# Four attention layers, each followed by a mixture-of-experts feed-forward block

A Trainium2 kernel in raw Bass, and a series of changes to it. Each change is traced through the code, then its result is given.

`Attention` builds one list of slots per step: S (scores), N (normalise), T (transpose), A (times values), Z and Y (output projections), and F (projections for the next batch). PE, vector, scalar and Pool all walk that list through `rounds`, each doing its own part of a slot, with batch s in step s, late slots for batch s - 1 and F slots for batch s + 1. PSUM banks pass between engines by counts: the producer's last matmul increments `filled[k]`, the reader increments `taken[k]`, and `use` and `before` compute the counts to wait for. The Trainium skill's page "TensorE: Matmul & The Clock Gate" states that matmuls complete in program order, so a wait on that last increment covers every earlier PE read. `va`, `va8`, `qT`, `kM` and `oT` have two buffers chosen by batch parity, while `pr` and `pT` have one buffer per group.

## The inputs

The reference program's inputs, by name, type and shape:

~~~text
x: float32 [8, 128, 128]
ctx_1024: float32 [8, 77, 128]
mask_BxSxS2_ik0: int32 [8, 128, 77]
mask_BxS2_if1: int32 [8, 77]
g_xattn: float32 [4]
g_ffn: float32 [4]
L0_xattn_Wq: float32 [128, 1024]
L0_xattn_Wk: float32 [128, 1024]
L0_xattn_Wv: float32 [128, 1024]
L0_xattn_Wo: float32 [1024, 128]
L0_ffn_w_router: float32 [8, 128]
L0_ffn_w_gate: float32 [256, 128]
L0_ffn_w_down: float32 [8, 128, 256]
L1_xattn_w_kv: float32 [128, 2048]
L1_xattn_w_q: float32 [128, 1024]
L1_xattn_w_out1: float32 [1024, 128]
L1_xattn_w_out2: float32 [128, 128]
L1_xattn_gamma: float32 [128]
L1_ffn_Wg: float32 [128, 8]
L1_ffn_bg: float32 [8]
L1_ffn_W1: float32 [8, 128, 256]
L1_ffn_b1: float32 [8, 256]
L1_ffn_W2: float32 [8, 256, 128]
L1_ffn_b2: float32 [8, 128]
L2_xattn_w_sim: float32 [384]
L2_xattn_b_sim: float32 [1]
L2_xattn_W_qv: float32 [512, 128]
L2_xattn_b_qv: float32 [128]
L2_ffn_gate_w: float32 [8, 128]
L2_ffn_gate_b: float32 [8]
L2_ffn_w1: float32 [8, 128, 512]
L2_ffn_b1: float32 [8, 512]
L2_ffn_w2: float32 [8, 512, 128]
L2_ffn_b2: float32 [8, 128]
L3_xattn_Wq: float32 [128, 128]
L3_xattn_Wk: float32 [128, 128]
L3_xattn_Wv: float32 [128, 128]
L3_xattn_Wo: float32 [128, 128]
L3_ffn_Wr: float32 [128, 8]
L3_ffn_br: float32 [8]
L3_ffn_ln_g: float32 [128]
L3_ffn_ln_b: float32 [128]
L3_ffn_W1: float32 [8, 128, 512]
L3_ffn_b1: float32 [8, 512]
L3_ffn_W2: float32 [8, 512, 128]
L3_ffn_b2: float32 [8, 128]
~~~

## The kernel

This version passes the check below. Parts that the changes do not touch are left out, as marked.

~~~python
from contextlib import ExitStack
import concourse.bass as bass
from concourse import mybir
F32 = mybir.dt.float32
I32 = mybir.dt.int32
ALU = mybir.AluOpType
ACT = mybir.ActivationFunctionType
AX_X = mybir.AxisListType.X
B = 8
S = 128
D = 128
K = 77
H = 16
G = 4
NG = H // G
E = 8
HALF = 4 * S
UNITS = 2 * E
CAPACITY = 160
NEG = -1.0e30
EPS = 1e-5
LAYERS = 4
class Chain:
    def __init__(self, eng, sem):
        self.eng, self.sem, self.base, self.n = eng, sem, 0, 0
    def at(self, base):
        self.base, self.n = base, 0
    def __call__(self, instruction):
        instruction.then_inc(self.sem, 1)
        self.n += 1
        self.eng.wait_ge(self.sem, self.base + self.n)
def positive(value):
    return not isinstance(value, int) or value > 0
class Attention:
    BANK = {"S": (0,), "T": (1,), "A": (2,), "Z": (3,), "Y": (3,), "F": (4, 5, 6, 7)}
    PROJECTED = BANK["F"]
    def __init__(self, fills, dh, scale, masked, hidden, lag, spread, start):
        self.fills, self.dh, self.scale, self.masked = fills, dh, scale, masked
        self.wide = dh == 64
        self.slots = []
        left = list(range(len(fills)))
        late = {}
        def due(kind, n, group, ticks, place):
            tick = group + ticks
            late.setdefault((tick % NG, place), []).append((kind, n, tick // NG))
        for g in range(NG):
            due("N", g, g, lag - 1, 1)
            due("T", g, g, lag, 2)
            if self.wide:
                due("A", g, g, lag + 1, 4)
        if self.wide:
            if hidden:
                due("Z", 0, 3, lag + 2, 1)
            due("Y", 0, 3, lag + 2, 5)
        else:
            due("A", 0, 3, lag + 1, 1)
            due("Y", 0, 3, lag + 1, 5)
        for tick in range(NG):
            self.slots.append(("S", tick, 0))
            for place in range(1, 6):
                self.slots += late.get((tick, place), [])
                if place in (1, 3, 5):
                    n = (spread[tick] + (5 - place) // 2) // 3
                    self.slots += [("F", left.pop(0), -1) for _ in range(n)]
        assert not left and max(s[2] for s in self.slots) == 1
        self.start = list(start)
        self.first = [sum(self.bank(("F", f)) == k for f in range(len(fills))) for k in range(8)]
        self.each = [sum(self.bank(s) == k for s in self.slots) for k in range(8)]
    def bank(self, slot):
        return None if slot[0] == "N" else self.BANK[slot[0]][slot[1] % len(self.BANK[slot[0]])]
    def there(self, slot, step):
        return not isinstance(step, int) or 0 <= step - slot[2] < B
    def before(self, bank, step):
        base = self.start[bank] + self.first[bank]
        if isinstance(step, int):
            return base + sum(self.bank(s) == bank and self.there(s, e) for e in range(step) for s in self.slots)
        one = self.before(bank, 1)
        return (step - 1) * self.each[bank] + one
    def use(self, kind, n, b):
        slot = next(s for s in self.slots if s[:2] == (kind, n))
        step, bank = b + slot[2], self.bank(slot)
        if isinstance(step, int) and step < 0:
            return bank, self.start[bank] + sum(self.bank(("F", f)) == bank for f in range(n))
        earlier = [s for s in self.slots[:self.slots.index(slot)] if self.bank(s) == bank and self.there(s, step)]
        return bank, self.before(bank, step) + len(earlier)
    def end(self):
        return [self.before(k, B + 1) for k in range(8)]
PROJECTIONS = {
    0: [("q", 0), ("qs", 0), ("k", 0), ("ks", 0), ("q", 1), ("qs", 1), ("k", 1), ("ks", 1), ("v", 0), ("v", 1)],
    1: [("q", 0), ("k", 0), ("q", 1), ("k", 1), ("v", 0), ("v", 1)],
    3: [("qk", 0), ("v", 0)],
}
SPREAD = {0: (3, 3, 2, 2), 1: (2, 1, 1, 2), 3: (1, 0, 0, 1)}
HIDDEN_BLOCKS = {0: 2, 1: 2, 2: 4, 3: 4}
SHARED = 0
def build(nc, A, out):
    ctx = ExitStack()
    with ctx:
        def sb(name, shape, dt=F32):
            return ctx.enter_context(nc.sbuf_tensor(name, shape, dt))
        sems = {}
        def sem(name):
            if name not in sems:
                sems[name] = ctx.enter_context(nc.semaphore(name))
            return sems[name]
        P = [ctx.enter_context(nc.psum_tensor(f"bank{i}", [128, 512], F32)) for i in range(8)]
        x = sb("x", [S, B, D])
        xn = sb("xn", [S, B, D])
        xnT = sb("xnT", [D, B, S])
        cx = sb("cx", [K, B, D])
        cxT = sb("cxT", [D, B, K])
        ident = sb("ident", [128, 128])
        ones = sb("ones", [128, 128])
        upper = sb("upper", [128, 128])
        gates = sb("gates", [128, 8])
        tg = sb("tg", [128, 8])
        half = sb("half", [128, 8])
        stats = sb("stats", [128, B, 6])
        mv = sb("mv", [128, B, 2])
        ve = sb("ve", [128, B])
        rstd = sb("rstd", [128, B])
        w = {}
        for n in ("L0q", "L0qs", "L0k", "L0ks", "L0v", "L0o", "L1q", "L1k", "L1v", "L1o"):
            w[n] = sb(n, [D, H * 64])
        for n in ("L1o2", "L3q", "L3k", "L3v", "L3o"):
            w[n] = sb(n, [D, D])
        gamma = sb("gamma", [128, D])
        cos = sb("cos", [128, S])
        sin = sb("sin", [128, S])
        headmask = sb("headmask", [128, H])
        maskI = sb("maskI", [S, B, K], I32)
        bias0 = sb("bias0", [S, B, K])
        validI = sb("validI", [128, B, K], I32)
        bias3 = sb("bias3", [S, B, K])
        causal = sb("causal", [S, K])
        wsim = sb("wsim", [D, 3])
        bsim = sb("bsim", [128, 1])
        wqv = sb("wqv", [D, 4, D])
        bqv = sb("bqv", [1, D])
        qT = [sb(f"qT{j}", [128, 8, S]) for j in range(2)]
        kM = [sb(f"kM{j}", [128, H, K]) for j in range(2)]
        va = [sb(f"va{j}", [K, H * 64]) for j in range(2)]
        va8 = [sb(f"va8{j}", [K, H * (D + 8)]) for j in range(2)]
        cb = [sb(f"cb{j}", [D, K]) for j in range(2)]
        k3 = sb("k3", [128, K])
        rope = [sb(f"rope{j}", [128, 2, 4, S]) for j in range(2)]
        sc = sb("sc", [S, NG, G, K])
        pr = sb("pr", [S, NG, G, K])
        pT = [sb(f"pT{g}", [K, G, S]) for g in range(NG)]
        mx = sb("mx", [S, NG, G])
        rc = sb("rc", [S, NG, G])
        oT = [sb(f"oT{j}", [128, 8, S]) for j in range(2)]
        zT = sb("zT", [D, S])
        yb = sb("yb", [S, B, D])
        wr = {n: sb(f"wr{n}", [D, E]) for n in range(4)}
        br = {n: sb(f"br{n}", [128, E]) for n in (1, 2, 3)}
        b2 = {n: sb(f"b2{n}", [E, D]) for n in (1, 2, 3)}
        wg = sb("wg", [D, 2 * 128])
        NB = {0: 2, 1: 2, 2: 4, 3: 4}
        row = {0: 2 * D, 1: 256 + 2 * D + 2, 2: 512 + 4 * D + 4, 3: 512 + 4 * D + 4}
        we = {n: [sb(f"we{n}{j}", [128, row[n]]) for j in range(2)] for n in range(4)}
        hT = [sb(f"hT{j}", [128, 4, HALF]) for j in range(2)]
        lng = sb("lng", [D, 2])
        small = {n: sb(f"r_{n}", [128, B, E]) for n in
                 ("L", "L2", "ex", "eq", "one1", "one2", "pri", "cb", "m")}
        col = {n: sb(f"c_{n}", [128, B]) for n in ("m1", "m2", "z", "rz", "km", "s")}
        combT = sb("combT", [E, B, S])
        c3 = sc[:, 0:2, :, :].rearrange("p a b k -> p (a b) k")
        c2 = sc[:, 2:4, :, :].rearrange("p a b k -> p (a b) k")
        aT = [sb(f"aT{j}", [K, S]) for j in range(2)]
        fq = qT[1]
        fm = yb
        fc = qT[0]
        sim = pr[:, 0:2, :, :].rearrange("p a b k -> p (a b) k")
        m8 = sb("m8", [S, B])
        nm8 = sb("nm8", [S, B])
        z8 = sb("z8", [S, B])
        mT = sb("mT", [B, S])
        row1 = sb("row1", [B, 4])
        bT = sb("bT", [S, B])
        hc = sb("hc", [D, B])
        filled = [sem(f"filled{i}") for i in range(8)]
        taken = [sem(f"taken{i}") for i in range(8)]
        uses, count, attn, ffn = {}, [0] * 8, {}, {}
        def plan_use(key, bank):
            uses[key] = (bank, count[bank])
            count[bank] += 1
        for b in range(B):
            plan_use(("cx", b), b)
        for n in range(4):
            for c_ in range(2):
                plan_use(("turn", f"a{n}", c_), 6 + c_)
            if n == 2:
                for b in range(B):
                    plan_use(("sim", b), b % 2)
                    plan_use(("aT", b), 2 + b % 2)
                    plan_use(("hq", b), 4 + b % 2)
                plan_use("mT", 6)
                plan_use("bT", 7)
                plan_use("hc", 6)
                for b in range(B):
                    plan_use(("feat", b), 6 + b % 2)
            else:
                attn[n] = Attention(PROJECTIONS[n], 8 if n == 3 else 64, 8.0 ** -0.5 if n == 3 else 64.0 ** -0.5,
                                    n != 1, n == 1, 2, SPREAD[n], count)
                count[:] = attn[n].end()
            for c_ in range(2):
                plan_use(("turn", f"f{n}", c_), 6 + c_)
            plan_use(("logits", n), 6)
            if n == 3:
                for c_ in range(2):
                    plan_use(("turn", "i3", c_), 6 + c_)
            if n == SHARED:
                plan_use("rank", 7)
            else:
                plan_use(("combT", n, 0), 6)
                plan_use(("combT", n, 1), 7)
            ffn[n] = list(count)
            if n == SHARED:
                for k in range(4):
                    count[k] += 1
            else:
                for k in range(4):
                    count[k] += UNITS if HIDDEN_BLOCKS[n] == 4 else UNITS // 2
            count[4] += UNITS // 2
            count[5] += UNITS // 2
            if n != SHARED:
                plan_use(("b2", n, 0), 4)
                plan_use(("b2", n, 1), 5)
        def hidden_use(n, i, q, nb):
            if HIDDEN_BLOCKS[n] == 4:
                return nb, 4 * i + (ffn[n][nb] + q)
            bank = 2 * (q % 2) + nb
            return bank, 2 * i + (ffn[n][bank] + q // 2)
        def out_use(n, i, q):
            return 4 + q % 2, 2 * i + (ffn[n][4 + q % 2] + q // 2)
        def fill(pe, use):
            if positive(use[1]):
                pe.wait_ge(taken[use[0]], use[1])
            return P[use[0]]
        def read(eng, use):
            eng.wait_ge(filled[use[0]], use[1] + 1)
            return P[use[0]]
        def after(eng, use):
            eng.wait_ge(taken[use[0]], use[1] + 1)
        block = ctx.enter_context(nc.Block())
        def bc(ap, shape):
            return ap.to_broadcast(shape)
        loads = {}
        def loaded(eng, group):
            eng.wait_ge(sem("ld_" + group), loads[group])
        def row_of(ap):
            return ap.rearrange("(a n) -> a n", a=1)
        def all_rows(ap, n):
            return row_of(ap).to_broadcast([128, n])
        plan = []
        def want(group, dst, src):
            plan.append((group, dst, src))
            loads[group] = loads.get(group, 0) + 16
        want("x", x[:, :, :], A["x"].rearrange("b t d -> t b d"))
        want("cx", cx[:, :, :], A["ctx_1024"].rearrange("b t d -> t b d"))
        want("gates", gates[:, 0:4], all_rows(A["g_xattn"], 4))
        want("gates", gates[:, 4:8], all_rows(A["g_ffn"], 4))
        want("w0", w["L0v"][:, :], A["L0_xattn_Wv"])
        want("w0", w["L0q"][:, :], A["L0_xattn_Wq"])
        want("w0", w["L0qs"][:, :], A["L0_xattn_Wq_swapped"])
        want("w0", w["L0k"][:, :], A["L0_xattn_Wk"])
        want("w0", w["L0ks"][:, :], A["L0_xattn_Wk_swapped"])
        want("cos", cos[:, :], A["rope_cos"])
        want("cos", sin[:, :], A["rope_sin"])
        want("mask", maskI[:, :, :], A["mask_BxSxS2_ik0"].rearrange("b q k -> q b k"))
        want("wo0", w["L0o"][:, :].rearrange("p (n d) -> p n d", d=D), A["L0_xattn_Wo"].rearrange("(n p) d -> p n d", p=128))
        want("f0", wr[0][:, :], A["L0_ffn_w_router"])
        want("f0", wg[:, :], A["L0_ffn_w_gate"])
        for j in range(2):
            want(f"e0{j}", we[0][j][:, :], A["L0_experts"][j])
        want("w1", w["L1v"][:, :], A["L1_xattn_w_kv"][:, H * 64:])
        want("w1", w["L1q"][:, :], A["L1_xattn_w_q"])
        want("w1", w["L1k"][:, :], A["L1_xattn_w_kv"][:, 0:H * 64])
        want("w1", w["L1o"][:, :].rearrange("p (n d) -> p n d", d=D), A["L1_xattn_w_out1"].rearrange("(n p) d -> p n d", p=128))
        want("w1", w["L1o2"][:, :], A["L1_xattn_w_out2"])
        want("w1", gamma[:, :], all_rows(A["L1_xattn_gamma"], D))
# ... lines 283 to 315 left out
            after(sp, uses["b2", 3, 1])
            sp.dma_start(out.rearrange("b t d -> t b d"), x[:, :, :]).then_inc(sem("stored"), 16)
            sp.wait_ge(sem("stored"), 16)
        def one(tile, b):
            return tile[:, bass.ds(b, 1), :].rearrange("p a n -> p (a n)")
        LN = {name: i for i, name in enumerate(("a0", "f0", "a1", "y1", "f1", "a2", "f2", "a3", "f3", "i3"))}
        def normalise(v, c, st, src, dst):
            for t in range(B):
                c(v.bn_stats(stats[:, t, :], src[:, t, :]))
                c(v.bn_aggr(mv[:, t, :], stats[:, t, :]))
            v.tensor_scalar(ve[:, :], mv[:, :, 1], EPS, None, ALU.add).then_inc(sem("ln_var"), 1)
            v.wait_ge(sem("ln_rstd"), LN[st] + 1)
            for t in range(B):
                v.tensor_scalar(dst[:, t, :], src[:, t, :], mv[:, t, 0:1], rstd[:, t:t + 1], ALU.subtract, ALU.mult)\
                 .then_inc(sem("ln_out"), 1)
        def root(g, st):
            g.wait_ge(sem("ln_var"), LN[st] + 1)
            g.tensor_tensor(rstd[:, :], ve[:, :], half[:, :], ALU.pow).then_inc(sem("ln_rstd"), 1)
        def turn_tensor(pe, st, src):
            for c_ in range(2):
                bank = fill(pe, uses["turn", st, c_])
                for t in range(4):
                    pe.wait_ge(sem("ln_out"), B * LN[st] + 4 * c_ + t + 1)
                    last = nc.tensor.transpose(bank[:, t * S:(t + 1) * S], src[:, 4 * c_ + t, :], ident[:, :])
                last.then_inc(filled[6 + c_], 1)
        def turn_scalar(a, st, dst):
            for c_ in range(2):
                bank = read(a, uses["turn", st, c_])
                if st == "i3":
                    nc.scalar.activation(dst[:, 4 * c_:4 * c_ + 4, :], bank[:, :].rearrange("p (t s) -> p t s", t=4),
                                         ACT.Identity, bias=lng[:, 1:2], scale=lng[:, 0:1]).then_inc(taken[6 + c_], 1)
                else:
                    nc.scalar.activation(dst[:, 4 * c_:4 * c_ + 4, :], bank[:, :].rearrange("p (t s) -> p t s", t=4),
                                         ACT.Copy).then_inc(taken[6 + c_], 1)
        def turned(eng, st):
            after(eng, uses["turn", st, 0])
            after(eng, uses["turn", st, 1])
        def rounds(eng, m, project, work):
            def step(s, parity):
                for slot in m.slots:
                    if m.there(slot, s):
                        kind, n, late = slot
                        if kind == "F":
                            project(s + 1, 1 - parity, n)
                        else:
                            work(kind, n, s - late, (parity + late) % 2)
            for f in range(len(m.fills)):
                project(0, 0, f)
            for s in (0, 1):
                step(s, s % 2)
            with eng.Fori(1, B // 2 - 1) as i:
                for j in range(2):
                    step(2 * i + j, j)
            for s in range(B - 2, B + 1):
                step(s, s % 2)
        def mha_tensor(pe, n):
            m = attn[n]
            def project(b, j, f):
                kind, part = m.fills[f]
                use = m.use("F", f, b)
                bank = fill(pe, use)
                xb, cxb = one(xnT, b), one(cxT, b)
                if kind == "v":
                    pe.wait_ge(sem(f"cb{n}"), b + 1)
                    width = 512 if m.wide else D
                    last = nc.tensor.matmul(bank[0:K, 0:width], cb[j][:, :], w[f"L{n}v"][:, part * 512:part * 512 + width],
                                            start=True, stop=True)
                elif kind == "qk":
                    nc.tensor.matmul(bank[:, 0:S], w["L3q"][:, :], xb, start=True, stop=True)
                    last = nc.tensor.matmul(bank[:, S:S + K], w["L3k"][:, :], cxb, start=True, stop=True)
                else:
                    rhs, width = (xb, S) if kind[0] == "q" else (cxb, K)
                    for i in range(4):
                        o = part * 512 + i * 128
                        last = nc.tensor.matmul(bank[:, i * width:(i + 1) * width], w[f"L{n}{kind}"][:, o:o + 128], rhs,
                                                start=True, stop=True)
                last.then_inc(filled[use[0]], 1)
            def projected(pe, b, values):
                for k in m.PROJECTED:
                    last = [f for f, (kind, _) in enumerate(m.fills) if (kind == "v") == values and m.bank(("F", f)) == k]
                    if last:
                        after(pe, m.use("F", last[-1], b))
            def work(kind, g, b, j):
                if kind != "N":
                    use = m.use(kind, g, b)
                    bank = fill(pe, use)
                    if kind == "A" and g == 0:
                        projected(pe, b, True)
                    if kind == "S":
                        if g == 0:
                            projected(pe, b, False)
                            if n == 0:
                                pe.wait_ge(sem("roped"), 6 * b + 6)
                            elif n == 1:
                                pe.wait_ge(sem("k_low"), 2 * b + 2)
                            else:
                                pe.wait_ge(sem("k_spread"), b + 1)
                        if m.wide:
                            for i in range(2):
                                h = G * g + 2 * i
                                last = nc.tensor.matmul(bank[:, 2 * i * K:2 * (i + 1) * K], qT[j][:, h // 2, :],
                                                        kM[j][:, h:h + 2, :], start=True, stop=True)
                        else:
                            last = nc.tensor.matmul(bank[:, 0:G * K], qT[j][:, 0, :], kM[j][:, G * g:G * g + G, :],
                                                    start=True, stop=True)
                    elif kind == "T":
                        pe.wait_ge(sem(f"weights{n}"), NG * b + (g + 1))
                        for i in range(G):
                            last = nc.tensor.transpose(bank[0:K, i * S:(i + 1) * S], pr[:, g, i, :], ident[:, :])
                    elif kind == "A" and m.wide:
                        after(pe, m.use("T", g, b))
                        for i in range(2):
                            h = G * g + 2 * i
                            last = nc.tensor.matmul(bank[:, 2 * i * S:2 * (i + 1) * S], va[j][:, h * 64:(h + 2) * 64],
                                                    pT[g][:, 2 * i:2 * i + 2, :], start=True, stop=True)
                    elif kind == "A":
                        after(pe, m.use("T", NG - 1, b))
                        for h in range(H):
                            last = nc.tensor.matmul(bank[:, 0:S], va8[j][:, h * D:(h + 1) * D], pT[h // G][:, h % G, :],
                                                    start=h == 0, stop=h == H - 1)
                    elif kind == "Z":
                        after(pe, m.use("A", NG - 1, b))
                        for i in range(8):
                            last = nc.tensor.matmul(bank[:, 0:S], w["L1o"][:, i * D:(i + 1) * D], oT[j][:, i, :],
                                                    start=i == 0, stop=i == 7)
                    elif n == 1:
                        last = nc.tensor.matmul(bank[:, 0:D], zT[:, :], w["L1o2"][:, :], start=True, stop=True)
                    else:
                        if n == 0:
                            loaded(pe, "wo0")
                        after(pe, m.use("A", NG - 1 if m.wide else 0, b))
                        blocks = 8 if m.wide else 1
                        for i in range(blocks):
                            last = nc.tensor.matmul(bank[:, 0:D], oT[j][:, i, :], w[f"L{n}o"][:, i * D:(i + 1) * D],
                                                    start=i == 0, stop=i == blocks - 1)
                    last.then_inc(filled[use[0]], 1)
            loaded(pe, f"w{n}")
            turned(pe, f"a{n}")
            if n == 0:
                for b in range(B):
                    after(pe, uses["cx", b])
            rounds(pe, m, project, work)
        def mha_vector(v, n):
            m = attn[n]
            def project(b, j, f):
                kind, part = m.fills[f]
                use = m.use("F", f, b)
                if f == 0:
                    if positive(b):
                        for k in m.PROJECTED:
                            v.wait_ge(filled[k], m.before(k, b - 1))
                    v.tensor_scalar(cb[j][:, :], one(cxT, b), 1.0, None, ALU.mult).then_inc(sem(f"cb{n}"), 1)
                if n == 0 and kind != "v":
                    is_k, is_swapped = kind[0] == "k", kind.endswith("s")
                    pair, width = 2 * part + is_k, K if is_k else S
                    if not is_swapped:
                        done = 6 * b + {0: -2, 1: 0, 2: 1, 3: 3}[pair]
                        if positive(done):
                            v.wait_ge(sem("roped"), done)
                    bank = read(v, use)
                    table = (sin if is_swapped else cos)[:, 0:width].unsqueeze(1).to_broadcast([128, 4, width])
                    v.tensor_tensor(rope[pair % 2][:, int(is_swapped), :, 0:width],
                                    bank[:, 0:4 * width].rearrange("p (n t) -> p n t", n=4), table, ALU.mult)\
                     .then_inc(taken[use[0]], 1)
                if n == 1 and kind == "k":
                    bank = read(v, use)
                    for e, done in ((0, sem("k_low")), (1, taken[use[0]])):
                        p_ = slice(64 * e, 64 * e + 64)
                        v.tensor_copy(kM[j][p_, 8 * part + e:8 * part + 8:2, :],
                                      bank[p_, 0:4 * K].rearrange("p (n t) -> p n t", n=4)).then_inc(done, 1)
            def work(kind, g, b, j):
                if kind != "N":
                    use = m.use(kind, g, b)
                    if kind == "S":
                        raw = read(v, use)[:, 0:G * K].rearrange("p (h k) -> p h k", h=G)
                        if m.masked:
                            bias = (bias0 if n == 0 else bias3)[:, bass.ds(b, 1), :].to_broadcast([S, G, K])
                            v.tensor_tensor(sc[:, g, :, :], raw, bias, ALU.add).then_inc(taken[use[0]], 1)
                            after(v, use)
                            raw = sc[:, g, :, :]
                        v.tensor_reduce(mx[:, g, :], raw, AX_X, ALU.max).then_inc(sem(f"max{n}"), 1)
                        v.wait_ge(sem(f"max{n}"), NG * b + (g + 1))
                        v.tensor_tensor(sc[:, g, :, :], raw, mx[:, g, :].unsqueeze(2).to_broadcast([S, G, K]), ALU.subtract)\
                         .then_inc(sem("shifted3" if n == 3 else "shifted0") if m.masked else taken[use[0]], 1)
                    if kind == "Y":
                        bank = read(v, use)
                        if n == 1:
                            v.tensor_copy(one(yb, b), bank[:, 0:D]).then_inc(taken[use[0]], 1)
                        else:
                            v.scalar_tensor_tensor(one(x, b), bank[:, 0:D], tg[:, n:n + 1], one(x, b), ALU.mult, ALU.add)\
                             .then_inc(taken[use[0]], 1)
                else:
                    v.wait_ge(sem(f"probs{n}"), NG * b + (g + 1))
                    v.tensor_reduce(mx[:, g, :], pr[:, g, :, :], AX_X, ALU.add).then_inc(sem(f"sum{n}"), 1)
                    v.wait_ge(sem(f"sum{n}"), NG * b + (g + 1))
                    v.reciprocal(rc[:, g, :], mx[:, g, :]).then_inc(sem(f"inverse{n}"), 1)
                    v.wait_ge(sem(f"inverse{n}"), NG * b + (g + 1))
                    v.tensor_tensor(pr[:, g, :, :], pr[:, g, :, :], rc[:, g, :].unsqueeze(2).to_broadcast([S, G, K]), ALU.mult)\
                     .then_inc(sem(f"weights{n}"), 1)
            rounds(v, m, project, work)
            after(v, m.use("Y", 0, B - 1))
        def mha_scalar(a, n):
            m = attn[n]
            def project(b, j, f):
                kind, part = m.fills[f]
                use = m.use("F", f, b)
                if kind == "v":
# ... lines 523 to 526 left out
                    else:
                        nc.scalar.activation(va8[j][:, :].rearrange("p (h e) -> p h e", h=H)[:, :, 0:8], bank[0:K, 0:D].rearrange("p (h d) -> p h d", h=H), ACT.Copy)\
                          .then_inc(taken[use[0]], 1)
                if n == 1 and kind == "q":
                    bank = read(a, use)
                    nc.scalar.activation(qT[j][:, 4 * part:4 * part + 4, :], bank[:, :].rearrange("p (n t) -> p n t", n=4),
# ... lines 533 to 539 left out
            def work(kind, g, b, j):
                if kind != "N":
                    use = m.use(kind, g, b)
                    if kind == "S":
                        if m.masked:
                            a.wait_ge(sem("shifted3" if n == 3 else "shifted0"), NG * b + (g + 1))
                        else:
                            after(a, use)
                        nc.scalar.activation(pr[:, g, :, :], sc[:, g, :, :], ACT.Exp, scale=m.scale).then_inc(sem(f"probs{n}"), 1)
                    if kind == "T":
                        bank = read(a, use)
                        nc.scalar.activation(pT[g][:, :, :], bank[0:K, :].rearrange("p (h t) -> p h t", h=G), ACT.Copy)\
                          .then_inc(taken[use[0]], 1)
                    if kind == "A":
                        bank = read(a, use)
                        if m.wide:
                            for e in range(2):
                                p_ = slice(64 * e, 64 * e + 64)
                                last = nc.scalar.activation(oT[j][p_, 2 * g:2 * g + 2, :],
                                                            bank[p_, :].rearrange("p (i e t) -> p i e t", i=2, e=2)[:, :, e, :], ACT.Copy)
                        else:
                            last = nc.scalar.activation(oT[j][:, 0, :], bank[:, 0:S], ACT.Copy)
                        last.then_inc(taken[use[0]], 1)
                    if kind == "Z":
                        bank = read(a, use)
                        nc.scalar.activation(zT[:, :], bank[:, 0:S], ACT.Relu).then_inc(taken[use[0]], 1)
            rounds(a, m, project, work)
        def mha_pool(g_, n):
            m = attn[n]
            def project(b, j, f):
                kind, part = m.fills[f]
                use = m.use("F", f, b)
                if n == 0 and kind.endswith("s"):
                    is_k = kind[0] == "k"
                    pair, width = 2 * part + is_k, K if is_k else S
# ... lines 575 to 597 left out
        def coat_tensor(pe):
# ... lines 599 to 601 left out
            for b in range(B):
                bank = fill(pe, uses["sim", b])
                nc.tensor.matmul(bank[:, 0:K], xnT[:, b, :], c3[:, b, :], start=True, stop=False)
                nc.tensor.matmul(bank[:, 0:K], ones[:, :], c2[:, b, :], start=False, stop=True).then_inc(filled[b % 2], 1)
                if b:
                    coat_turn(pe, b - 1)
# ... lines 608 to 616 left out
            for b in range(B):
                last = nc.tensor.matmul(bank[:, b:b + 1], xn[:, b, :], bT[:, b:b + 1], start=True, stop=True)
            last.then_inc(filled[6], 1)
            for b in range(B):
                bank = fill(pe, uses["feat", b])
                pe.wait_ge(sem("by_bar"), b + 1)
                for i, feature in enumerate((xnT, fq, fm, fc)):
                    nc.tensor.matmul(bank[:, 0:D], feature[:, b, :], wqv[:, i, :], start=i == 0, stop=False)
                nc.tensor.matmul(bank[:, 0:D], ones[0:1, :], bqv[:, :], start=False, stop=True).then_inc(filled[6 + b % 2], 1)
        def coat_turn(pe, b):
            bank = fill(pe, uses["aT", b])
            pe.wait_ge(sem("a_weights"), b + 1)
            nc.tensor.transpose(bank[0:K, 0:S], sim[:, b, :], ident[:, :]).then_inc(filled[2 + b % 2], 1)
            bank = fill(pe, uses["hq", b])
            after(pe, uses["aT", b])
            nc.tensor.matmul(bank[:, 0:S], cx[:, b, :], aT[b % 2][:, :], start=True, stop=True).then_inc(filled[4 + b % 2], 1)
        def coat_scalar(a):
            for b in range(B):
                a.wait_ge(sem("largest_neg"), b + 1)
                nc.scalar.activation(sim[:, b, :], sim[:, b, :], ACT.Exp, bias=nm8[:, b:b + 1], accum_out=z8[:, b:b + 1])\
                  .then_inc(sem("a_exp"), 1)
                if b:
                    coat_take(a, b - 1)
            coat_take(a, B - 1)
            a.wait_ge(sem("row_max"), 1)
            nc.scalar.activation(mT[:, :], mT[:, :], ACT.Exp, bias=row1[:, 0:1], accum_out=row1[:, 1:2]).then_inc(sem("row_exp"), 1)
        def coat_take(a, b):
            bank = read(a, uses["aT", b])
            nc.scalar.activation(aT[b % 2][:, :], bank[0:K, 0:S], ACT.Copy).then_inc(taken[2 + b % 2], 1)
        def coat_vector(v, c):
# ... lines 647 to 649 left out
            def features(b):
                bank = read(v, uses["hq", b])
                c(v.tensor_copy(fq[:, b, :], bank[:, 0:S]))
                v.tensor_tensor(fm[:, b, :], bank[:, 0:S], xnT[:, b, :], ALU.mult).then_inc(taken[4 + b % 2], 1)
            def weights(b):
                v.wait_ge(sem("a_exp"), b + 1)
                c(v.reciprocal(col["rz"][:, b:b + 1], z8[:, b:b + 1]))
                v.tensor_scalar(sim[:, b, :], sim[:, b, :], col["rz"][:, b:b + 1], None, ALU.mult).then_inc(sem("a_weights"), 1)
# ... lines 658 to 673 left out
            after(v, uses["mT"])
            v.tensor_reduce(row1[:, 0:1], mT[:, :], AX_X, ALU.max, negate=True).then_inc(sem("row_max"), 1)
            v.wait_ge(sem("row_exp"), 1)
            c(v.reciprocal(row1[:, 2:3], row1[:, 1:2]))
# ... lines 678 to 691 left out
        def ffn_loop(eng, unit):
            with eng.Fori(0, E // 2 - 1) as i:
                for q in range(4):
                    unit(i, q)
            for q in range(4):
                unit(E // 2 - 1, q)
        def ffn_tensor(pe, n):
# ... lines 699 to 701 left out
            def hidden(i, q):
                j = q // 2
                if n != SHARED and q % 2 == 0:
                    pe.wait_ge(sem(f"ld_e{n}{j}"), 16 * i + 16)
                weights = wg if n == SHARED else we[n][j]
                for nb in range(blocks):
                    use = hidden_use(n, i, q, nb)
                    bank = fill(pe, use)
                    nc.tensor.matmul(bank[:, :], weights[:, nb * 128:(nb + 1) * 128], src[:, 4 * (q % 2):4 * (q % 2) + 4, :],
                                     start=True, stop=True).then_inc(filled[use[0]], 1)
            def outputs(i, q):
                j, c_ = q // 2, q % 2
                offset = 0 if n == SHARED else width
                if n == SHARED and c_ == 0:
                    pe.wait_ge(sem(f"ld_e{n}{j}"), 16 * i + 16)
                use = out_use(n, i, q)
# ... lines 718 to 729 left out
            def unit(i, q):
                if n != SHARED:
                    if q < 3:
                        hidden(i, q + 1)
                    elif not isinstance(i, int):
                        hidden(i + 1, 0)
                outputs(i, q)
# ... lines 737 to 739 left out
            for t in range(B):
                last = nc.tensor.matmul(bank[:, t * E:(t + 1) * E], xnT[:, t, :], wr[n][:, :], start=True, stop=True)
            last.then_inc(filled[6], 1)
            if n == 3:
# ... lines 744 to 746 left out
            if n == SHARED:
                hidden(0, 1)
                pe.wait_ge(sem("chosen"), 1)
                bank = fill(pe, uses["rank"])
                nc.tensor.matmul(bank[:, 0:E], upper[:, :], small["m"][:, 0, :], start=True, stop=True)
                nc.tensor.matmul(bank[:, E:B * E], upper[:, :], small["m"][:, 1:B, :], start=True, stop=False)
                for t in range(B - 2, -1, -1):
                    later = B - 1 - t
                    last = nc.tensor.matmul(bank[:, (t + 1) * E:B * E], ones[:, :],
                                            small["m"][:, t:t + 1, :].to_broadcast([128, later, E]),
                                            start=False, stop=t == 0, skip_group_check=t > 0)
                last.then_inc(filled[7], 1)
            ffn_loop(pe, unit)
            if n != SHARED:
# ... lines 761 to 767 left out
                for c_ in range(2):
                    bank = fill(pe, uses["b2", n, c_])
                    after(pe, uses["combT", n, c_])
                    for t in range(4):
                        last = nc.tensor.matmul(bank[:, t * D:(t + 1) * D], combT[:, 4 * c_ + t, :], b2[n][:, :],
                                                start=True, stop=True)
                    last.then_inc(filled[4 + c_], 1)
        def ffn_scalar(a, n):
            blocks = HIDDEN_BLOCKS[n]
            func = {0: ACT.Silu, 1: ACT.Relu, 2: ACT.Gelu, 3: ACT.Relu}[n]
            def hidden(i, q):
                for nb in range(blocks):
                    use = hidden_use(n, i, q, nb)
                    bank = read(a, use)
                    if n == SHARED:
                        nc.scalar.activation(hT[q % 2][:, nb, :], bank[:, :], func).then_inc(taken[use[0]], 1)
                    else:
                        at = 2 * 128 * blocks + nb
                        nc.scalar.activation(hT[q % 2][:, nb, :], bank[:, :], func, bias=we[n][q // 2][:, at:at + 1])\
                          .then_inc(taken[use[0]], 1)
            def unit(i, q):
                if q < 3:
                    hidden(i, q + 1)
                elif not isinstance(i, int):
                    hidden(i + 1, 0)
# ... lines 793 to 806 left out
        def ffn_vector(v, c, n):
            s3 = small
            def wide(tile):
                return tile[:, :].unsqueeze(2).to_broadcast([128, B, E])
            def first_largest(values, largest, chosen):
                c(v.tensor_tensor(s3["eq"][:, :, :], values[:, :, :], wide(largest), ALU.is_equal))
                c(v.tensor_tensor(s3["eq"][:, :, :], s3["eq"][:, :, :], s3["pri"][:, :, :], ALU.mult))
                c(v.tensor_reduce(col["km"][:, :], s3["eq"][:, :, :], AX_X, ALU.max))
                c(v.tensor_tensor(chosen[:, :, :], s3["eq"][:, :, :], wide(col["km"]), ALU.is_equal))
# ... lines 816 to 858 left out
            def unit(i, q):
                use = out_use(n, i, q)
                bank = read(v, use)
                v.wait_ge(taken[use[0]], use[1])
                for t in range(4):
                    tile = 4 * (q % 2) + t
                    last = v.scalar_tensor_tensor(x[:, tile, :], bank[:, t * D:(t + 1) * D],
                                                  s3["cb"][:, tile, bass.ds(2 * i + q // 2, 1)], x[:, tile, :], ALU.mult, ALU.add)
                last.then_inc(taken[use[0]], 1)
# ... lines 868 to 916 left out
        CONSTANTS = 15 + E
# ... lines 918 to 980 left out
def kernel(**inputs):
# ... lines 982 to 996 left out
    def rows(a):
        e, r, m = a.shape
        return a.reshape(e, r // 128, 128, m).transpose(0, 2, 1, 3).reshape(e, 128, -1)
# ... lines 1000 to 1008 left out
    arrays["rope_cos"], arrays["rope_sin"] = (_np.tile(a, (2, 1)).astype(_np.float32) for a in one_head)
    nc = _bacc.Bacc("TRN2", target_bir_lowering=False, num_devices=1)
    aps, feed = {}, {}
    for n, a in arrays.items():
        a = _np.ascontiguousarray(a)
        feed[f"in_{n}"] = a
        aps[n] = nc.dram_tensor(f"in_{n}", a.shape, mybir.dt.from_np(a.dtype), kind="ExternalInput").ap()
    out = nc.dram_tensor("out_0", (B, S, D), F32, kind="ExternalOutput").ap()
# ... lines 1017 to 1020 left out
~~~

## The check

Each version is built for the chip and then run in the instruction-level simulator with its race detector on. The run must end, and the outputs must be finite and agree with the reference within bounds. A version can fail by a data race (a PSUM bank conflict among them), a semaphore race, a deadlock, NaN or inf, wrong values, a read of memory that it has not written, or a refusal by the build. The simulator fills memory that was never written with NaN and refuses most reads of bytes that still belong to an earlier tile.

## Change 1, to the kernel above

~~~diff
--- before.py
+++ after.py
@@ -44,7 +44,7 @@
             tick = group + ticks
             late.setdefault((tick % NG, place), []).append((kind, n, tick // NG))
         for g in range(NG):
-            due("N", g, g, lag - 1, 1)
+            due("N", g, g, 0, 5)
             due("T", g, g, lag, 2)
             if self.wide:
                 due("A", g, g, lag + 1, 4)
@@ -58,10 +58,10 @@
         for tick in range(NG):
             self.slots.append(("S", tick, 0))
             for place in range(1, 6):
-                self.slots += late.get((tick, place), [])
                 if place in (1, 3, 5):
                     n = (spread[tick] + (5 - place) // 2) // 3
                     self.slots += [("F", left.pop(0), -1) for _ in range(n)]
+                self.slots += late.get((tick, place), [])
         assert not left and max(s[2] for s in self.slots) == 1
         self.start = list(start)
         self.first = [sum(self.bank(("F", f)) == k for f in range(len(fills))) for k in range(8)]
@@ -86,11 +86,11 @@
     def end(self):
         return [self.before(k, B + 1) for k in range(8)]
 PROJECTIONS = {
-    0: [("q", 0), ("qs", 0), ("k", 0), ("ks", 0), ("q", 1), ("qs", 1), ("k", 1), ("ks", 1), ("v", 0), ("v", 1)],
-    1: [("q", 0), ("k", 0), ("q", 1), ("k", 1), ("v", 0), ("v", 1)],
+    0: [("q", 0), ("qs", 0), ("k", 0), ("ks", 0), ("v", 0), ("v", 1), ("q", 1), ("qs", 1), ("k", 1), ("ks", 1)],
+    1: [("q", 0), ("k", 0), ("v", 0), ("q", 1), ("k", 1), ("v", 1)],
     3: [("qk", 0), ("v", 0)],
 }
-SPREAD = {0: (3, 3, 2, 2), 1: (2, 1, 1, 2), 3: (1, 0, 0, 1)}
+SPREAD = {0: (3, 2, 3, 2), 1: (2, 1, 2, 1), 3: (1, 0, 0, 1)}
 HIDDEN_BLOCKS = {0: 2, 1: 2, 2: 4, 3: 4}
 SHARED = 0
 def build(nc, A, out):
@@ -202,7 +202,7 @@
                     plan_use(("feat", b), 6 + b % 2)
             else:
                 attn[n] = Attention(PROJECTIONS[n], 8 if n == 3 else 64, 8.0 ** -0.5 if n == 3 else 64.0 ** -0.5,
-                                    n != 1, n == 1, 2, SPREAD[n], count)
+                                    n != 1, n == 1, 2 if n == 3 else 1, SPREAD[n], count)
                 count[:] = attn[n].end()
             for c_ in range(2):
                 plan_use(("turn", f"f{n}", c_), 6 + c_)
@@ -399,11 +399,10 @@
                 if kind != "N":
                     use = m.use(kind, g, b)
                     bank = fill(pe, use)
-                    if kind == "A" and g == 0:
-                        projected(pe, b, True)
                     if kind == "S":
                         if g == 0:
-                            projected(pe, b, False)
+                            for k in m.PROJECTED:
+                                pe.wait_ge(taken[k], m.before(k, b))
                             if n == 0:
                                 pe.wait_ge(sem("roped"), 6 * b + 6)
                             elif n == 1:
~~~

N moves to place 5 of its own tick, F slots precede late ones, PROJECTIONS and SPREAD are reordered, layers 0 and 1 use lag 1, and PE waits for all projections at S. Two things are to be checked: whether each v projection overwrites only va[j] columns whose earlier A readers have finished, and whether the taken waits at S cover the values A reads.

With lag 1, A0 and A1 of batch s stand at ticks 2 and 3 of step s, and A2 and A3 at ticks 0 and 1 of step s + 1, all at place 4. Step s projects batch s + 1 into the buffer that batch s - 1 used. Layer 0 has v0 at tick 1 place 3 and v1 at tick 2 place 1; layer 1 has them at place 1 of ticks 1 and 3. Part 0 is heads 0 to 7, read by A0 and A1 in step s - 1. Part 1 is heads 8 to 15, last read by A3 at tick 1. The scalar engine's `read(a, use)` for those A slots waits for filled[2] before it reaches v. Layer 3 keeps lag 2: A at tick 2, v at tick 3.

`m.before(k, b)` counts `first` plus the uses in steps 0 to b - 1, which is every fill through batch b. In layer 0, v0 (f = 4) and v1 (f = 5) lie on banks 4 and 5, where the wait asks for start + 3(b + 1). PE issued those fills before step b, and A of batch b stands behind the wait.

Verdict: it passes the check.

Result: the version passed the check.

## Change 2, to the kernel above

~~~diff
--- before.py
+++ after.py
@@ -390,20 +390,14 @@
                         last = nc.tensor.matmul(bank[:, i * width:(i + 1) * width], w[f"L{n}{kind}"][:, o:o + 128], rhs,
                                                 start=True, stop=True)
                 last.then_inc(filled[use[0]], 1)
-            def projected(pe, b, values):
-                for k in m.PROJECTED:
-                    last = [f for f, (kind, _) in enumerate(m.fills) if (kind == "v") == values and m.bank(("F", f)) == k]
-                    if last:
-                        after(pe, m.use("F", last[-1], b))
             def work(kind, g, b, j):
                 if kind != "N":
                     use = m.use(kind, g, b)
                     bank = fill(pe, use)
-                    if kind == "A" and g == 0:
-                        projected(pe, b, True)
                     if kind == "S":
                         if g == 0:
-                            projected(pe, b, False)
+                            for k in m.PROJECTED:
+                                pe.wait_ge(taken[k], m.before(k, b))
                             if n == 0:
                                 pe.wait_ge(sem("roped"), 6 * b + 6)
                             elif n == 1:
~~~

The change removes projected and its two calls, and makes PE wait at S with g == 0 until taken reaches m.before(k, b) on every bank in PROJECTED. Two things are to be checked: whether m.before(k, b) counts every fill of batch b, the v fills that A reads included, and whether all those fills can be taken before PE issues that S.

`before` starts from `self.start[bank] + self.first[bank]` and adds the bank's uses in steps 0 to b - 1. `first` is batch 0 and step e projects batch e + 1, so the sum runs through batch b. Layer 0 has v0 (f = 8) on bank 4 and v1 (f = 9) on bank 5, three fills per batch each: start + 3(b + 1). Layer 1 has f = 4 and f = 5 on the same banks, giving start + 2(b + 1). Layer 3 has v0 alone on bank 5. Every v fill is counted, and A of batch b follows S0 of batch b in PE's program.

The q and k fills were awaited at this spot before, so only the v fills are new here. For b = 0 they come from the `project(0, 0, f)` loop; for later batches they stand at tick 3 of step b - 1, at places 1 and 3 (layer 3 has one, at place 1). PE has issued them all when it meets the wait. The scalar engine takes them after the Exp of S3 and, for v1, after T1. Those need vector's S3 and N1, also in step b - 1. Nothing there needs S0 of step b, so no circle forms.

Verdict: it passes the check.

Result: the version passed the check.

## Change 3, on top of change 1

~~~diff
--- before.py
+++ after.py
@@ -90,7 +90,7 @@
     1: [("q", 0), ("k", 0), ("v", 0), ("q", 1), ("k", 1), ("v", 1)],
     3: [("qk", 0), ("v", 0)],
 }
-SPREAD = {0: (3, 2, 3, 2), 1: (2, 1, 2, 1), 3: (1, 0, 0, 1)}
+SPREAD = {0: (3, 3, 3, 1), 1: (2, 2, 2, 0), 3: (1, 1, 0, 0)}
 HIDDEN_BLOCKS = {0: 2, 1: 2, 2: 4, 3: 4}
 SHARED = 0
 def build(nc, A, out):
@@ -390,11 +390,6 @@
                         last = nc.tensor.matmul(bank[:, i * width:(i + 1) * width], w[f"L{n}{kind}"][:, o:o + 128], rhs,
                                                 start=True, stop=True)
                 last.then_inc(filled[use[0]], 1)
-            def projected(pe, b, values):
-                for k in m.PROJECTED:
-                    last = [f for f, (kind, _) in enumerate(m.fills) if (kind == "v") == values and m.bank(("F", f)) == k]
-                    if last:
-                        after(pe, m.use("F", last[-1], b))
             def work(kind, g, b, j):
                 if kind != "N":
                     use = m.use(kind, g, b)
~~~

The change gives SPREAD new values, which moves projections to earlier ticks in layers 0, 1 and 3, and deletes the function projected. Two things are to be checked: whether in layers 0 and 1 each v projection writes va[j] only after A has read those columns for batch b - 2, and whether in layer 3 the same order holds between the va8[j] write and A.

Take the buffer of batch b, written in step b - 1 and last used by batch b - 2. In layers 0 and 1, A0 and A1 of batch b - 2 ran at ticks 2 and 3 of step b - 2; A2 and A3 run at ticks 0 and 1, place 4, of step b - 1. Layer 0 now has v0 at tick 1 place 3 and v1 at tick 1 place 5. Layer 1 has v0 at tick 1 place 1 and v1 at tick 2 place 3. Heads 8 to 15 are replaced only behind A3, so these layers hold. `projected` had no caller left.

Layer 3 has lag 2, so `due("A", 0, 3, lag + 1, 1)` puts A at tick 2, one step late. With (1, 1, 0, 0), v0 moves to tick 1 place 1. In step s the scalar engine writes va8[(s + 1) % 2], then takes T3 of batch s - 1 at place 2. PE's A for batch s - 1 waits for that T3 and reads the same buffer. The order is fixed, so nothing races, but A of batches 0 to 5 uses the values of batches 2 to 7. The output is finite and wrong.

Verdict: it gives wrong values.

Result: the version gave wrong values.

~~~text
output 0 (8, 128, 128): relative error 5.305e-01 (under 2e-2 is asked for); farthest at (1, 1, 119): 7.858368396759033 for -13.273985862731934
~~~

## Change 4, to the kernel above

~~~diff
--- before.py
+++ after.py
@@ -399,11 +399,10 @@
                 if kind != "N":
                     use = m.use(kind, g, b)
                     bank = fill(pe, use)
-                    if kind == "A" and g == 0:
-                        projected(pe, b, True)
                     if kind == "S":
                         if g == 0:
-                            projected(pe, b, False)
+                            for k in m.PROJECTED:
+                                pe.wait_ge(taken[k], m.before(k, b))
                             if n == 0:
                                 pe.wait_ge(sem("roped"), 6 * b + 6)
                             elif n == 1:
~~~

The change replaces both calls of projected with one loop at S with g == 0 that waits for taken[k] to reach m.before(k, b), and leaves the function defined. Two things are to be checked: whether the wait at S reaches no further than fills issued in earlier slots, and whether it still orders the scalar engine's writes of va and va8 before A reads them.

S0 heads each step's list, because `self.slots.append(("S", tick, 0))` runs before any place. `m.before(k, b)` sums over `range(step)`, so F slots of step b are not counted. For b = 0 in layer 0 it asks for 3, 3, 2 and 2 fills beyond start on banks 4 to 7, exactly the ten that `project(0, 0, f)` issued. In layer 3 banks 6 and 7 have no fills; their start is the count that `turned(pe, f"a{n}")` already awaited. The wait never reaches past issued work.

In layer 3 the activation into va8[j] itself carries `.then_inc(taken[use[0]], 1)`. The removed call waited for use + 1 of the last v fill on a bank. For v0 of layer 0 (f = 8, third on bank 4) that is start + 3b + 2 + 1, equal to `m.before(4, b)`. Layer 1 has v as the second and last fill on banks 4 and 5, and layer 3 has v alone on bank 5, so those thresholds are equal too. The same wait now stands at S0 instead of A, ahead of every A of the batch. The unused function emits nothing.

Verdict: it passes the check.

Result: the version passed the check.

## Change 5, on top of change 1

This one passes the check and is taken as given; a later change starts from it.

~~~diff
--- before.py
+++ after.py
@@ -390,11 +390,6 @@
                         last = nc.tensor.matmul(bank[:, i * width:(i + 1) * width], w[f"L{n}{kind}"][:, o:o + 128], rhs,
                                                 start=True, stop=True)
                 last.then_inc(filled[use[0]], 1)
-            def projected(pe, b, values):
-                for k in m.PROJECTED:
-                    last = [f for f, (kind, _) in enumerate(m.fills) if (kind == "v") == values and m.bank(("F", f)) == k]
-                    if last:
-                        after(pe, m.use("F", last[-1], b))
             def work(kind, g, b, j):
                 if kind != "N":
                     use = m.use(kind, g, b)
~~~

## Change 6, on top of change 2

~~~diff
--- before.py
+++ after.py
@@ -44,7 +44,7 @@
             tick = group + ticks
             late.setdefault((tick % NG, place), []).append((kind, n, tick // NG))
         for g in range(NG):
-            due("N", g, g, lag - 1, 1)
+            due("N", g, g, 0, 5)
             due("T", g, g, lag, 2)
             if self.wide:
                 due("A", g, g, lag + 1, 4)
@@ -58,10 +58,10 @@
         for tick in range(NG):
             self.slots.append(("S", tick, 0))
             for place in range(1, 6):
-                self.slots += late.get((tick, place), [])
                 if place in (1, 3, 5):
                     n = (spread[tick] + (5 - place) // 2) // 3
                     self.slots += [("F", left.pop(0), -1) for _ in range(n)]
+                self.slots += late.get((tick, place), [])
         assert not left and max(s[2] for s in self.slots) == 1
         self.start = list(start)
         self.first = [sum(self.bank(("F", f)) == k for f in range(len(fills))) for k in range(8)]
@@ -202,7 +202,7 @@
                     plan_use(("feat", b), 6 + b % 2)
             else:
                 attn[n] = Attention(PROJECTIONS[n], 8 if n == 3 else 64, 8.0 ** -0.5 if n == 3 else 64.0 ** -0.5,
-                                    n != 1, n == 1, 2, SPREAD[n], count)
+                                    n != 1, n == 1, 2 if n == 3 else 1, SPREAD[n], count)
                 count[:] = attn[n].end()
             for c_ in range(2):
                 plan_use(("turn", f"f{n}", c_), 6 + c_)
~~~

The change moves N to place 5 of its own tick, puts F slots ahead of late slots within a place, and sets lag to 1 for layers 0 and 1. Two things are to be checked: whether pr[:, g] and pT[g] are rewritten only after T and A of the previous batch have read them, and whether A has finished with va[j] before a v projection rewrites it.

In layers 0 and 1, T0 to T2 of batch b stand at ticks 1 to 3 of step b and T3 at tick 0 of step b + 1. The Exp into pr[:, g] for batch b + 1 is at tick g of step b + 1, and S3 there is tick 3. The scalar engine takes each T through filled[1] before that Exp, so PE's transposes have read pr. A0 and A1 are at ticks 2 and 3 of step b, A2 and A3 at ticks 0 and 1 of step b + 1. The next copies into pT[g] come at ticks 1, 2 and 3 of step b + 1 and tick 0 of step b + 2, after the scalar engine's wait on filled[2]. In layer 3, T2 and T3 are at ticks 0 and 1 of step b + 1, and A at tick 2 place 1 precedes T0 of batch b + 1 at place 2.

PROJECTIONS and SPREAD keep v0 and v1 at tick 3, places 1 and 3. In step s, A3 of batch s - 1 is at tick 1, and layer 3's A at tick 2 precedes its v at tick 3. Every A of batch s - 1 has been taken before that v is.

Verdict: it passes the check.

Result: the version passed the check.

## Change 7, on top of change 5

~~~diff
--- before.py
+++ after.py
@@ -58,6 +58,7 @@
         for tick in range(NG):
             self.slots.append(("S", tick, 0))
             for place in range(1, 6):
+                self.slots += late.get((tick, place), [])
                 if place in (1, 3, 5):
                     n = (spread[tick] + (5 - place) // 2) // 3
                     self.slots += [("F", left.pop(0), -1) for _ in range(n)]
~~~

The change adds, ahead of the F slots of each place, a line that appends late.get((tick, place), []) to self.slots; the line behind them stays. Two things are to be checked: whether each N, T, A, Z and Y slot stands in self.slots exactly once, and whether the count that use returns for a slot matches the increments of filled and taken made before it.

`self.slots += late.get((tick, place), [])` now runs twice per place. In layer 0 the 13 late slots become 26, and the assert still holds. With `spread[0]` of 3, tick 0 place 5 lists N0, F for ("k", 0), N0. In step 0 the doubled T3 and A2 of tick 0 are one step late and absent, so N0 is the first doubled slot to run. Vector's first N0 ends by writing pr[:, 0] and incrementing weights0. Its second N0 waits for probs0 >= 1, already met, and `tensor_reduce` reads pr[:, 0].

Vector waits for sum0 and inverse0 but never for weights0; only PE does. The Trainium skill's page "VectorE: DVE Perf Modes" says the drain between two ops does not make a same-engine read safe. The rope product and its waits for roped and filled[6] lie between, but none of these waits covers the write of pr, so the detector reports a data race on pr.

The counts are broken too. `use` takes `self.slots.index(slot)`, the first copy, so both T0 slots wait for the same taken[1] value, and PE can rewrite bank 1 under the scalar engine's read. That is at tick 1, later.

Verdict: it fails with a data race.

Result: the version failed with a data race.

~~~text
RaceCondition: Single-core race (core 0)
READ(pr) without proper synchronization with prior op WRITE(pr) which is DVE instruction #44, but this READ is only synchronized with DVE instructions through #43.
Prior Instruction I-6355 : DVE TensorTensor wait:S[inverse0]>=1 out=[dt.float32@pr_set:[[1232, 128], [1, 308]]] in=[dt.float32@pr_set:[[1232, 128], [1, 308]], dt.float32@rc_set:[[16, 128], [1, 4], [0, 77]]] op=AluOpType.mult  update:S[weights0]++1
Current Instruction I-6360 : DVE TensorReduce wait:S[probs0]>=1 out=[dt.float32@mx_set:[[16, 128], [1, 4]]] in=[dt.float32@pr_set:[[1232, 128], [77, 4], [1, 77]]] op=AluOpType.add axis=AxisListType.X  update:S[sum0]++1
~~~
